# A change to a kernel

A Trainium2 kernel in raw Bass. Each change is traced through the code before it is run; then its result is given, and at the end why.

## The inputs

From the reference program:

~~~python
kernel_name = 'mk_vit_tower_cls_d4_tok_img256_r4_ffa447'
~~~

The reference program's inputs, by name, type and shape:

~~~text
x: float32 [2, 64, 128, 64]
cls_tok: float32 [1, 1, 64]
L0_tok_W: float32 [64, 1152]
L0_attn_x_mix: float32 [6, 64]
L0_attn_W_r: float32 [64, 64]
L0_attn_W_k: float32 [64, 64]
L0_attn_W_v: float32 [64, 64]
L0_attn_W_o: float32 [64, 64]
L0_attn_A_w: float32 [64, 64]
L0_attn_B_w: float32 [64, 64]
L0_attn_b_w: float32 [64]
L0_attn_A_a: float32 [64, 64]
L0_attn_B_a: float32 [64, 64]
L0_attn_b_a: float32 [64]
L0_attn_A_g: float32 [64, 128]
L0_attn_B_g: float32 [128, 64]
L0_attn_k_k: float32 [64]
L0_attn_k_a: float32 [64]
L0_attn_r_k: float32 [64]
L0_attn_gn_w: float32 [64]
L0_attn_gn_b: float32 [64]
L0_ffn_attention_mask: float32 [8, 1, 1, 1024]
L0_ffn_wr: float32 [64, 1]
L0_ffn_br: float32 [1]
L0_ffn_w1: float32 [64, 256]
L0_ffn_b1: float32 [256]
L0_ffn_w2: float32 [256, 64]
L0_ffn_b2: float32 [64]
L1_attn_Wq: float32 [64, 64]
L1_attn_bq: float32 [64]
L1_attn_Wk: float32 [64, 64]
L1_attn_bk: float32 [64]
L1_attn_Wv: float32 [64, 64]
L1_attn_bv: float32 [64]
L1_ffn_ln1_w: float32 [64]
L1_ffn_ln2_w: float32 [64]
L1_ffn_wq: float32 [64, 64]
L1_ffn_wk: float32 [32, 64]
L1_ffn_wv: float32 [32, 64]
L1_ffn_wo: float32 [64, 64]
L1_ffn_router_w: float32 [8, 64]
L1_ffn_w1: float32 [8, 170, 64]
L1_ffn_w2: float32 [8, 64, 170]
L1_ffn_w3: float32 [8, 170, 64]
L2_attn_w_qkv: float32 [192, 64]
L2_attn_w_proj: float32 [64, 64]
L2_attn_qn_w: float32 [2]
L2_attn_kn_w: float32 [2]
L2_ffn_router_w: float32 [32, 64]
L2_ffn_router_b: float32 [32]
L2_ffn_W1: float32 [32, 64, 16]
L2_ffn_b1: float32 [32, 16]
L2_ffn_W2: float32 [32, 16, 64]
L2_ffn_b2: float32 [32, 64]
L3_attn_wq: float32 [512, 65]
L3_attn_wv: float32 [512, 65]
L3_attn_wk: float32 [8, 64]
L3_attn_fanout_w: float32 [64, 65]
L3_attn_a2a: int32 [255]
L3_ffn_gate_w: float32 [64, 8]
L3_ffn_gate_b: float32 [8]
L3_ffn_w1: float32 [8, 64, 256]
L3_ffn_b1: float32 [8, 256]
L3_ffn_w2: float32 [8, 256, 64]
L3_ffn_b2: float32 [8, 64]
~~~

## The kernel

This version passes the check below. Parts that the changes do not touch are left out, as marked.

~~~python
from contextlib import ExitStack
import numpy as np
import concourse.bass as bass
from concourse import mybir
ALU = mybir.AluOpType
ACT = mybir.ActivationFunctionType
F32 = mybir.dt.float32
I32 = mybir.dt.int32
BF16 = mybir.dt.bfloat16
AX = mybir.AxisListType
B = 2
D = 64
SEQ = 1025
P = 114
NT = 9
T = B * NT
PADSEQ = P * NT
COLS = B * PADSEQ
GRP = 3 * P
NG = T // 3
LAST = P - 2
DECAY = -0.6065306597126334
MID = 56
# ... lines 24 to 27 left out
        self.eng, self.sem, self.n = eng, sem, 0
# ... lines 29 to 32 left out
def constants():
    c = {}
    ident = np.eye(128, dtype=np.float32)
    c["c_ident"] = ident
    c["c_ident2"] = np.concatenate([np.eye(64), np.eye(64)]).astype(np.float32)
# ... lines 38 to 41 left out
        for g in range(4):
            dft[g, slot, g] = (-np.sin(ang) if imag else np.cos(ang)) / 4.0
    dft = dft.reshape(72, 64)
    c["c_dft"] = dft.astype(np.float32)
    s = np.arange(P)[:, None]
# ... lines 47 to 54 stand in the diff
        lev.append(((s // (2 * l)) == (t // (2 * l))) & ((s // l) % 2 == 0) & ((t // l) % 2 == 1))
    halves = np.zeros((P, 8, 64), np.float32)
    for k, m in enumerate(lev[0:6] + [-lev[0].T.astype(np.float32), np.eye(P)]):
        halves[0:64, k] = m[0:64, 0:64]
        halves[64:P, k, 0:P - 64] = m[64:P, 64:P]
    c["c_halves"] = halves
    c["c_before"] = (t < s).astype(np.float32)
    rm = np.ones((P, 1), np.float32)
    rm[P - 1] = 0.0
    c["c_rowmask"] = rm
    fold = np.zeros((128, 240), np.float32)
# ... lines 66 to 100 left out
def bc(ap, n):
    return ap.unsqueeze(1).to_broadcast([ap.shape[0], n, ap.shape[1]])
# ... lines 103 to 107 left out
        self.ps = ctx.enter_context(nc.psum_tensor("ps", [128, 8, 512], F32))
        self.h = self.sb("h", [P, T, D])
        self.ident = self.sb("ident", [128, 128])
        self.written = nc.alloc_semaphore(name="out_written")
        self.sems = []
    def sb(self, name, shape, dt=F32, ctx=None):
        return (ctx or self.ctx).enter_context(self.nc.sbuf_tensor(name, shape, dt))
    def sem(self, name):
        self.sems.append(self.nc.alloc_semaphore(name=name))
        return self.sems[-1]
# ... lines 118 to 120 left out
            def _(pool):
                self.nc.clear_and_free_semaphores(self.sems)
# ... lines 123 to 125 left out
def transposes(nc, K, src, rows, cols, done, free=None):
# ... lines 127 to 135 left out
        ins = nc.tensor.transpose(K.ps[:, u // 3, (u % 3) * P:(u % 3 + 1) * P],
                                  x[:, 2 * u:2 * u + 2, :].rearrange("p a b -> p (a b)"), K.ident[0:P, 0:P])
        if u % 3 == 2:
            ins.then_inc(done, 1)
def layernorm_dve(nc, dve, link, x, out, tmp, st, var_ready, std_ready, eps=1e-5):
# ... lines 141 to 153 left out
def stage_embed(nc, K, A):
    with ExitStack() as ctx:
        sb = lambda n, s: K.sb("em_" + n, s, ctx=ctx)
        sem = lambda n: K.sem("em_" + n)
# ... lines 158 to 166 left out
        emb_ps, emb_sb, tr_ps, edge_ok = sem("emb_ps"), sem("emb_sb"), sem("tr_ps"), sem("edge_ok")
        h_ok = sem("h_ok")
        ps = K.ps
        x = A["x"]
        with nc.Block() as block:
            @block.sync
            def _(sp):
                W = A["L0_tok_W"].rearrange("(a g) (s c) -> g s a c", g=4, c=64)
# ... lines 175 to 181 left out
                sp.dma_start(K.ident[:], A["c_ident"]).then_inc(id_in, 16)
# ... lines 183 to 187 left out
            def _(act):
                for i in range(2):
                    act.wait_ge(wc_ps, i + 1)
                    nc.scalar.copy(Wc[:, :, 32 * i:32 * i + 32].rearrange("p l o -> p o l"),
                                   ps[:, 2 + i, :].rearrange("p (o l) -> p o l", l=16)).then_inc(wc_sb, 1)
                for g in range(NG):
                    act.wait_ge(tr_ps, g + 1)
                    nc.scalar.copy(K.h[:, 3 * g:3 * g + 3, :].rearrange("p a b -> p (a b)"),
                                   ps[0:P, g % 3, 0:192]).then_inc(h_ok, 1)
# ... lines 197 to 213 left out
            def _(pe):
# ... lines 215 to 220 left out
                def turn(g):
# ... lines 222 to 225 left out
                    ins.then_inc(tr_ps, 1)
                pe.wait_ge(wc_sb, 2)
                for b in range(2):
                    pe.wait_ge(x_in[b], 32)
                    pe.wait_ge(pad_ok, b + 1)
                    for l in range(16):
                        for half in range(2):
                            rows = slice(64 * half, 64 * half + 64)
# ... lines 234 to 248 left out
def stage_rwkv(nc, K, A):
    outer = ExitStack()
    with outer:
        sb = lambda n, s: K.sb("rw_" + n, s, ctx=outer)
        TM = sb("TM", [P, T, 384])
        pre = dict(rows=sb("rows", [P, 5, 64]), rel=sb("rel", [P, 2, P]), sums=sb("sums", [P, 2]),
                   mask4=sb("mask4", [P, 4, P]), half=sb("half", [P, 8, 64]),
                   scaled_in=K.sem("rw_scaled_in"), chunks_in=K.sem("rw_chunks_in"))
        rwkv_projections(nc, K, A, TM, pre)
        QT = sb("QT", [128, T, 3, P])
        BK = sb("BK", [P, T, 2, 64])
# ... lines 260 to 266 stand in the diff
        rwkv_output(nc, K, A, TM, O, bonus)
R_, K_, V_, G_, W_, A_ = (slice(64 * i, 64 * i + 64) for i in range(6))
def rwkv_projections(nc, K, A, TM, pre):
    with ExitStack() as ctx:
        sb = lambda n, s: K.sb("rp_" + n, s, ctx=ctx)
        sem = lambda n: K.sem("rp_" + n)
        ps, ident = K.ps, K.ident
        x2 = sb("x2", [P, T, 128])
        tmp = sb("tmp", [P, T, 64])
        st = sb("st", [P, 4, T])
        S = sb("S", [128, 2, PADSEQ + 1])
# ... lines 278 to 285 left out
        tr_ps, s_top, s_bot = sem("tr_ps"), sem("s_top"), sem("s_bottom")
# ... lines 287 to 290 left out
        with nc.Block() as block:
            @block.sync
            def _(sp):
                for half in range(2):
                    rows = slice(64 * half, 64 * half + 64)
                    for _, name, c, n in order:
                        sp.dma_start(WA[rows, c:c + n], A["L0_attn_" + name]).then_inc(w_in, 16)
                    with nc.allow_non_contiguous_dma(reason="six columns"):
                        sp.dma_start(mix[rows, :], A["L0_attn_x_mix"].rearrange("i d -> d i")).then_inc(mix_in, 16)
# ... lines 300 to 303 left out
                for i, n in enumerate(("b_w", "b_a", "k_k", "k_a", "r_k")):
                    sp.dma_start(pre["rows"][:, i, :], row(A["L0_attn_" + n], P)).then_inc(pre["scaled_in"], 16)
                sp.dma_start(pre["rel"][:], A["c_rel"]).then_inc(pre["scaled_in"], 16)
                sp.dma_start(pre["sums"][:], A["c_sums"]).then_inc(pre["scaled_in"], 16)
# ... lines 308 to 310 left out
            def _(pool):
                nc.gpsimd.memset(BB[:], 0.0).then_inc(z_ok, 1)
                pool.wait_ge(z_ok, 1)
                nc.gpsimd.memset(S[64:128, :, 0:1], 0.0).then_inc(z_ok, 1)
                pool.wait_ge(z_ok, 2)
                pool.wait_ge(x_ready, 1)
                nc.gpsimd.tensor_copy(x2[:, :, 64:128], x2[:, :, 0:64]).then_inc(x_twice, 1)
            @block.vector
            def _(dve):
# ... lines 320 to 328 left out
                for g in range(NG):
                    dve.wait_ge(tr_ps, g + 1)
# ... lines 331 to 336 left out
                for t in range(1, T, 2):
                    dve.wait_ge(tm_ps, t + 1)
                    nc.vector.tensor_copy(TM[:, t, :], ps[0:P, t % 8, 0:384]).then_inc(tm_dve, 1)
            @block.scalar
            def _(act):
                root_act(nc, act, st[:], var_ready, std_ready)
                for g in range(NG):
                    act.wait_ge(tr_ps, g + 1)
# ... lines 345 to 352 left out
                for t in range(0, T, 2):
                    act.wait_ge(tm_ps, t + 1)
                    nc.scalar.copy(TM[:, t, :], ps[0:P, t % 8, 0:384]).then_inc(tm_act, 1)
            @block.tensor
            def _(pe):
# ... lines 358 to 376 left out
                for t in range(T):
# ... lines 378 to 383 left out
                    c = slice(t * P, (t + 1) * P)
# ... lines 385 to 388 left out
def rwkv_scaled(nc, K, A, TM, QT, BK, Y, bonus, F, pre):
    with ExitStack() as ctx:
        sb = lambda n, s: K.sb("rs_" + n, s, ctx=ctx)
        sem = lambda n: K.sem("rs_" + n)
        ps, ident = K.ps, K.ident
        rows, rel, sums, c_in = pre["rows"], pre["rel"], pre["sums"], pre["scaled_in"]
        Bt, Kt = BK[:, :, 0], BK[:, :, 1]
        kk = sb("kk", [P, T, 64])
# ... lines 397 to 414 stand in the diff
            @block.vector
            def _(dve):
# ... lines 417 to 494 stand in the diff
        sb = lambda n, s: K.sb("rc_" + n, s, ctx=ctx)
        ps, ident = K.ps, K.ident
        sem = lambda n: K.sem("rc_" + n)
        M4 = sb("M4", [P, T, 4, P])
        XF = sb("XF", [P, T, P])
        mask4, half, c_in = pre["mask4"], pre["half"], pre["chunks_in"]
        sub, eye = half[:, 6], half[:, 7]
        flat = lambda a: a.rearrange("p a b -> p (a b)")
        LOW, HIGH, HB = slice(0, 64), slice(64, P), P - 64
        with ExitStack() as inner:
# ... lines 505 to 514 left out
            with nc.Block() as block:
# ... lines 516 to 575 left out
                def ident_add(dve, k):
# ... lines 577 to 580 left out
                    nc.vector.tensor_tensor(x, x, bc(eye, 12), ALU.add).then_inc(x0, 1)
# ... lines 582 to 610 left out
                def _(act):
                    for n in range(N):
                        act.wait_ge(t1_ps, n + 1)
                        if n >= GRPS:
                            act.wait_ge(dx_ps, n - GRPS + 1)
                        h = slice(0, P) if n < LAST else HIGH
                        nc.scalar.copy(flat(T1[h, n % GRPS]), ps[h, n % 4, 0:128]).then_inc(t1_sb, 1)
                @block.gpsimd
                def _(pool):
# ... lines 620 to 624 left out
                    for k in range(3):
# ... lines 626 to 631 left out
                        link(tt(NL[LOW, 0, s, :], M4[LOW, s, 0, LOW], bc(half[LOW, 1], 6), ALU.mult))
                        tt(NL[HIGH, 0, s, 0:HB], M4[HIGH, s, 0, HIGH], bc(half[HIGH, 1, 0:HB], 6),
                           ALU.mult).then_inc(nl_ok, 1)
                        pool.wait_ge(nl_ok, k + 1)
                    for lvl in range(1, len(LEVELS)):
                        if lvl >= 2:
                            pool.wait_ge(t1_ps, (lvl - 1) * GRPS)
                        link(tt(NL[LOW, lvl % 2], M4[LOW, :, 0, LOW], bc(half[LOW, lvl + 1], T), ALU.mult))
                        tt(NL[HIGH, lvl % 2, :, 0:HB], M4[HIGH, :, 0, HIGH], bc(half[HIGH, lvl + 1, 0:HB], T),
                           ALU.mult).then_inc(nl_ok, 1)
                        pool.wait_ge(nl_ok, lvl + 3)
                    pool.wait_ge(dx_ok, LAST)
# ... lines 644 to 654 stand in the diff
        with nc.Block() as block:
            @block.tensor
            def _(pe):
                for t in range(T):
                    ins = nc.tensor.matmul(ps[0:P, t // 6, (t % 6) * 64:(t % 6) * 64 + 64], M4[:, t, 2, :],
                                           TM[:, t, V_], start=True, stop=True)
                    if t % 6 == 5:
                        ins.then_inc(by_ps, 1)
                for g in range(NG):
                    pe.wait_ge(by_sb, g // 2 + 1)
                    if g >= 5:
                        pe.wait_ge(uz_sb, g - 4)
                    for t in range(3 * g, 3 * g + 3):
                        ins = nc.tensor.matmul(ps[0:P, 3 + g % 5, (t % 3) * 128:(t % 3) * 128 + 128], XF[:, t, :],
# ... lines 669 to 689 stand in the diff
                                lhs, rhs, start=(term == 0), stop=(term == (2 if c else 1)))
# ... lines 691 to 702 stand in the diff
                    for k in range(3):
                        ins = nc.tensor.transpose(ps[0:P, 5 + q, 128 * k:128 * k + 128], OF[:, q, k * P:(k + 1) * P],
                                                  ident[:])
                    ins.then_inc(ot_ps, 1)
            @block.scalar
            def _(act):
                for q in range(3):
                    act.wait_ge(by_ps, q + 1)
                    nc.scalar.copy(Y[:, 6 * q:6 * q + 6, 0:64],
                                   ps[0:P, q, 0:384].rearrange("p (a b) -> p a b", a=6)).then_inc(by_sb, 1)
# ... lines 713 to 718 stand in the diff
                for q in range(3):
                    act.wait_ge(ot_ps, q + 1)
# ... lines 721 to 741 stand in the diff
        sem = lambda n: K.sem("ro_" + n)
        ps = K.ps
        tmp = sb("tmp", [P, T, 64])
        on = sb("on", [P, T, 64])
# ... lines 746 to 750 left out
        c_in, chain, var_ready, std_ready = sem("c_in"), sem("chain"), sem("var"), sem("std")
        o_ok, tr_ps, tr_sb, y_ps = sem("o_ok"), sem("tr_ps"), sem("tr_sb"), sem("y_ps")
        with nc.Block() as block:
            @block.sync
            def _(sp):
                sp.dma_start(gn[:, 0, :], row(A["L0_attn_gn_w"], P)).then_inc(c_in, 16)
                sp.dma_start(gn[:, 1, :], row(A["L0_attn_gn_b"], P)).then_inc(c_in, 16)
                sp.wait_ge(z_ok, 1)
                for k in range(2):
                    sp.dma_start(Wo2[64 * k:64 * k + 64, 64 * k:64 * k + 64], A["L0_attn_W_o"]).then_inc(c_in, 16)
            @block.gpsimd
            def _(pool):
                nc.gpsimd.memset(Wo2[:], 0.0).then_inc(z_ok, 1)
            @block.vector
            def _(dve):
# ... lines 766 to 773 left out
                tt(on[:], on[:], TM[:, :, G_], ALU.mult).then_inc(o_ok, 1)
# ... lines 775 to 779 left out
            def _(act):
                root_act(nc, act, st[:], var_ready, std_ready)
                for q in range(3):
                    act.wait_ge(tr_ps, q + 1)
                    nc.scalar.copy(OT[:, q], ps[:, q, 0:GRP]).then_inc(tr_sb, 1)
            @block.tensor
            def _(pe):
                pe.wait_ge(o_ok, 1)
                pair_transposes(nc, K, on, tr_ps)
                pe.wait_ge(c_in, 64)
                for q in range(3):
                    pe.wait_ge(tr_sb, q + 1)
                    for k in range(3):
                        ins = nc.tensor.matmul(ps[0:P, 3 + q, 128 * k:128 * k + 128], OT[:, q, k * P:(k + 1) * P],
                                               Wo2[:], start=True, stop=True)
                    ins.then_inc(y_ps, 1)
def stage_depths(nc, K, A):
    KEEP = SEQ // 2 - 1
    with ExitStack() as ctx:
        sb = lambda n, s: K.sb("md_" + n, s, ctx=ctx)
        sem = lambda n: K.sem("md_" + n)
        ps = K.ps
        xn, tmp, st = sb("xn", [P, T, 64]), sb("tmp", [P, T, 64]), sb("st", [P, 4, T])
        wr = sb("wr", [P, 64])
        br = sb("br", [P, 1])
        before = sb("before", [P, P])
# ... lines 806 to 813 left out
        c_in, chain, var_ready, std_ready = sem("c_in"), sem("chain"), sem("var"), sem("std")
        x_ok, w_ok, tr_ps, tr_sb, row_ps, row_sb = (sem("x_ok"), sem("w_ok"), sem("tr_ps"), sem("tr_sb"),
                                                    sem("row_ps"), sem("row_sb"))
        hid_ps, hid_sb, y_ps, y_sb = sem("hid_ps"), sem("hid_sb"), sem("y_ps"), sem("y_sb")
        with nc.Block() as block:
            @block.sync
            def _(sp):
                sp.dma_start(wr[:], row(A["L0_ffn_wr"].rearrange("d o -> (d o)"), P)).then_inc(c_in, 16)
                sp.dma_start(br[:], row(A["L0_ffn_br"], P)).then_inc(c_in, 16)
                sp.dma_start(before[:], A["c_before"]).then_inc(c_in, 16)
                sp.dma_start(w1[:], A["L0_ffn_w1"]).then_inc(c_in, 16)
                sp.dma_start(w2[:], A["L0_ffn_w2"].rearrange("(k p) d -> p k d", p=128)).then_inc(c_in, 16)
                with nc.allow_non_contiguous_dma(reason="two columns"):
                    sp.dma_start(b1[:], A["L0_ffn_b1"].rearrange("(k p) -> p k", p=128)).then_inc(c_in, 16)
                sp.dma_start(b2[:], row(A["L0_ffn_b2"], 1)).then_inc(c_in, 16)
# ... lines 829 to 866 left out
            def _(act):
                root_act(nc, act, st[:], var_ready, std_ready)
                for g in range(NG):
                    act.wait_ge(tr_ps, g + 1)
                    nc.scalar.copy(XT[:, g * GRP:(g + 1) * GRP], ps[0:64, g, 0:GRP]).then_inc(tr_sb, 1)
# ... lines 872 to 880 left out
            def _(pe):
# ... lines 882 to 884 left out
                transposes(nc, K, lambda t: wc[:, t:t + 1].to_broadcast([P, P]), P, P, row_ps,
                           free=lambda g: pe.wait_ge(tr_sb, g + 1))
# ... lines 887 to 902 left out
def stage_linear(nc, K, A):
    H = 8
    with ExitStack() as ctx:
        sb = lambda n, s: K.sb("la_" + n, s, ctx=ctx)
        sem = lambda n: K.sem("la_" + n)
        ps = K.ps
        xn, tmp, st = sb("xn", [P, T, 64]), sb("tmp", [P, T, 64]), sb("st", [P, 4, T])
# ... lines 910 to 931 left out
        c_in, chain, var_ready, std_ready = sem("c_in"), sem("chain"), sem("var"), sem("std")
        x_ok, wt_ps, wt_sb, tr_ps, tr_sb = sem("x_ok"), sem("wt_ps"), sem("wt_sb"), sem("tr_ps"), sem("tr_sb")
# ... lines 934 to 945 left out
        with nc.Block() as block:
# ... lines 947 to 963 left out
            def _(pool):
                nc.gpsimd.memset(XE[:], 0.0).then_inc(ones_ok, 1)
                pool.wait_ge(ones_ok, 1)
                nc.gpsimd.memset(ones8[:], 1.0).then_inc(ones_ok, 1)
                pool.wait_ge(ones_ok, 2)
                nc.gpsimd.memset(v1[:, :, 128:129], 1.0).then_inc(ones_ok, 1)
                pool.wait_ge(ones_ok, 3)
                nc.gpsimd.memset(ve[:, 16:17], 1.0).then_inc(ones_ok, 1)
                pool.wait_ge(ones_ok, 4)
                nc.gpsimd.memset(XT[64:65, :], 1.0).then_inc(ones_ok, 1)
            @block.vector
            def _(dve):
# ... lines 976 to 980 left out
                for b in range(B):
                    dve.wait_ge(tr_sb, 3 * b + 3)
# ... lines 983 to 1006 left out
                tt(heads(D[:]), bc(gm[:], H), bcl(eye8, 16), ALU.mult).then_inc(d_ok, 1)
# ... lines 1008 to 1029 left out
                for b in range(B):
                    src = ps[:, 4, 8 * b:8 * b + 8].unsqueeze(1).to_broadcast([128, H, 8])
# ... lines 1032 to 1155 left out
def rms_dve(nc, dve, link, x, out, tmp, st, wrow, var_ready, std_ready, eps=1e-6):
# ... lines 1157 to 1163 left out
def stage_gqa(nc, K, A):
    with ExitStack() as ctx:
        x2 = K.sb("gq_x", [P, T, 64], ctx=ctx)
        W = ExpertWeights(K, ctx)
        gqa_attention(nc, K, A, x2, W)
        moe_top2(nc, K, A, x2, W)
class ExpertWeights:
    NE, FF = 8, 170
    HID = NE * FF
    NCH = -(-HID // 128)
    def __init__(self, K, ctx):
        self.rows = [min(128, self.HID - 128 * c) for c in range(self.NCH)]
        HID, NCH = self.HID, self.NCH
# ... lines 1177 to 1181 left out
    def inputs(self, K, ctx):
        HID, NCH = self.HID, self.NCH
# ... lines 1184 to 1195 left out
def gqa_attention(nc, K, A, x2, W):
    with ExitStack() as ctx:
        QT = K.sb("gq_QT", [99, 4, COLS], BF16, ctx=ctx)
# ... lines 1199 to 1207 left out
def gqa_prepare(nc, K, A, x2, Q6, QT, KT, V1, WoT, W):
    with ExitStack() as ctx:
        sb = lambda n, s, dt=F32: K.sb("ga_" + n, s, dt, ctx=ctx)
        sem = lambda n: K.sem("ga_" + n)
        ps = K.ps
        xh, tmp, st, st2 = sb("xh", [P, T, 64]), sb("tmp", [P, T, 64]), sb("st", [P, 4, T]), sb("st2", [P, 4, T])
# ... lines 1214 to 1224 left out
        c_in, chain, var_ready, std_ready = sem("c_in"), sem("chain"), sem("var"), sem("std")
        x_ok, wt_ps, wt_sb, tr_ps, tr_sb = sem("x_ok"), sem("wt_ps"), sem("wt_sb"), sem("tr_ps"), sem("tr_sb")
# ... lines 1227 to 1231 left out
        with nc.Block() as block:
# ... lines 1233 to 1253 left out
            def _(pool):
                nc.gpsimd.memset(WT[:], 0.0).then_inc(w_zero, 1)
                pool.wait_ge(w_zero, 1)
                nc.gpsimd.memset(WoT[:], 0.0).then_inc(w_zero, 1)
                pool.wait_ge(w_zero, 2)
                nc.gpsimd.memset(K6[:, :, :, 96:99], 1.0).then_inc(z_ok, 1)
                pool.wait_ge(z_ok, 1)
                nc.gpsimd.memset(Q6[:, :, :, 96:99], 0.0).then_inc(z_ok, 1)
                pool.wait_ge(z_ok, 2)
                nc.gpsimd.memset(V1[:], 1.0).then_inc(z_ok, 1)
# ... lines 1264 to 1304 left out
            def _(act):
# ... lines 1306 to 1309 left out
                for k in range(2):
                    rows = slice(64 * k, 64 * k + 64)
# ... lines 1312 to 1326 left out
            def _(pe):
# ... lines 1328 to 1342 left out
                for n in range(NTR):
# ... lines 1344 to 1348 left out
                    for j in range(3):
                        src = Q6[:, 3 * g + j, h] if h < 4 else K6[:, 3 * g + j, h - 4]
                        ins = nc.tensor.transpose(ps[0:99, n % 8, :].bitcast(BF16)[:, j * P:(j + 1) * P], src, identb[:])
                    ins.then_inc(t_ps, 1)
def gqa_maxima(nc, K, A, Q6, QT, KT, W):
    NH = 4
    with ExitStack() as ctx:
        sb = lambda n, s, dt=F32: K.sb("gm_" + n, s, dt, ctx=ctx)
        sem = lambda n: K.sem("gm_" + n)
        ps = K.ps
# ... lines 1359 to 1364 left out
        c_in, z_ok, chain, s_ps, max_ok, aug_ok, t_ps, t_act, t_dve = (
            sem("c_in"), sem("zeros"), sem("chain"), sem("s_ps"), sem("max_ok"), sem("aug_ok"), sem("t_ps"),
            sem("t_act"), sem("t_dve"))
# ... lines 1368 to 1378 left out
        with nc.Block() as block:
            @block.sync
            def _(sp):
                sp.dma_start(neg[:], A["c_negmask"]).then_inc(c_in, 16)
# ... lines 1383 to 1398 left out
            def _(dve):
# ... lines 1400 to 1403 left out
                for n in range(UNITS):
# ... lines 1405 to 1411 left out
                    nc.vector.tensor_tensor_reduce(out=junk[:, n % 8], in0=ps[0:P, b0 + i // 3, c:c + P], in1=neg[:],
                                                   scale=1.0, scalar=-3e38, op0=ALU.add, op1=ALU.max,
# ... lines 1414 to 1492 left out
def gqa_attend(nc, K, A, QT, KT, V1, WoT, x2):
# ... lines 1494 to 1504 left out
    with ExitStack() as ctx:
        sb = lambda n, s, dt=F32: K.sb("gt_" + n, s, dt, ctx=ctx)
        sem = lambda n: K.sem("gt_" + n)
        ps = K.ps
        PT = sb("PT", [P, 4, 2, GRP])
        Y = sb("Y", [128, 2, GRP])
        Yt = sb("Yt", [P, T, 4, 16])
        rec = sb("rec", [P, 2, 3, 4])
        YT = sb("YT", [128, 3, GRP])
        s_ps, exp_ok, mask_ok, av_ps, y_sb, yt_ps, y_ok = (sem("s_ps"), sem("exp_ok"), sem("mask_ok"), sem("av_ps"),
                                                           sem("y_sb"), sem("yt_ps"), sem("y_ok"))
        tr_ps, tr_sb, o_ps, chain = sem("tr_ps"), sem("tr_sb"), sem("o_ps"), sem("chain")
        with nc.Block() as block:
            @block.gpsimd
            def _(pool):
                for n, (b, c, j, hp) in enumerate(units):
                    if j >= 3 * c:
                        pool.wait_ge(exp_ok, n + 1)
                        d = PT[:, n % 4, :, 0:P]
                        nc.gpsimd.affine_select(out=d, in_=d, compare_op=ALU.is_ge, fill=0.0, base=0,
                                                pattern=[[0, 2], [1, P]], channel_multiplier=-1).then_inc(mask_ok, 1)
# ... lines 1526 to 1611 left out
def moe_top2(nc, K, A, x2, W):
    NE, HID, NCH, rows = W.NE, W.HID, W.NCH, W.rows
    KW = 96
    with ExitStack() as ctx:
        sb = lambda n, s, dt=F32: K.sb("mt_" + n, s, dt, ctx=ctx)
        sem = lambda n: K.sem("mt_" + n)
        ps = K.ps
        xf, tmp, st = sb("xf", [P, T, 128]), sb("tmp", [P, T, 64]), sb("st", [P, 4, T])
# ... lines 1620 to 1633 left out
        H = sb("H", [128, 4, GRP])
        OT = sb("OT", [128, 2, GRP])
        eye2 = sb("eye2", [128, 64])
        c_in, chain, var_ready, std_ready, pch = (sem("c_in"), sem("chain"), sem("var"), sem("std"),
                                                  sem("pool_chain"))
        x_ok, tr_ps, xa_sb, x_parts = sem("x_ok"), sem("tr_ps"), sem("xa_sb"), sem("x_parts")
# ... lines 1640 to 1646 left out
            def _(sp):
                sp.dma_start(lnw[:], row(A["L1_ffn_ln2_w"], P)).then_inc(c_in, 16)
                sp.dma_start(before8[:], A["c_before8"]).then_inc(c_in, 16)
                sp.dma_start(exf[:], A["c_expand"]).then_inc(c_in, 16)
            @block.gpsimd
            def _(pool):
                link = Chain(pool, pch)
                link(nc.gpsimd.memset(lp[:], 0.0))
                pool.wait_ge(c_in, 48)
                link(nc.gpsimd.tensor_copy(ex[:], exf[:]))
# ... lines 1657 to 1804 left out
        sb = lambda n, s, dt=F32: K.sb("pa_" + n, s, dt, ctx=ctx)
# ... lines 1806 to 1817 left out
        sb = lambda n, s, dt=F32: K.sb("pp_" + n, s, dt, ctx=ctx)
        sem = lambda n: K.sem("pp_" + n)
        ps = K.ps
        xn, tmp, st = sb("xn", [P, T, 64]), sb("tmp", [P, T, 64]), sb("st", [P, 4, T])
# ... lines 1822 to 1830 left out
        c_in, chain, var_ready, std_ready = sem("c_in"), sem("chain"), sem("var"), sem("std")
        x_ok, wt_ps, wt_sb, tr_ps, tr_sb, last_sb = (sem("x_ok"), sem("wt_ps"), sem("wt_sb"), sem("tr_ps"),
                                                     sem("tr_sb"), sem("last_sb"))
# ... lines 1834 to 1842 left out
            def _(sp):
                sp.dma_start(W3[:], A["L2_attn_w_qkv"].rearrange("(a o) d -> o a d", a=3)).then_inc(c_in, 16)
                sp.dma_start(wp[:], A["L2_attn_w_proj"]).then_inc(c_in, 16)
                sp.dma_start(qkw[:, 0], row(A["L2_attn_qn_w"], 128)).then_inc(c_in, 16)
                sp.dma_start(qkw[:, 1], row(A["L2_attn_kn_w"], 128)).then_inc(c_in, 16)
            @block.gpsimd
            def _(pool):
                nc.gpsimd.memset(zero[:], 0.0).then_inc(zero_ok, 1)
                nc.gpsimd.memset(V1[:], 1.0).then_inc(ones_ok, 1)
# ... lines 1852 to 1962 left out
def pairs_attend(nc, K, A, Q12, K12, V1, qk, Yt, YL):
    SCALE = float(np.float32(1.0 / np.sqrt(2)))
# ... lines 1965 to 1993 left out
    with ExitStack() as ctx:
        sb = lambda n, s, dt=F32: K.sb("pt_" + n, s, dt, ctx=ctx)
        sem = lambda n: K.sem("pt_" + n)
        ps = K.ps
        identb = sb("identb", [128, 128], BF16)
        keep = sb("keep", [128, 128])
        QT = sb("QT", [128, 2, 1024], BF16)
# ... lines 2001 to 2004 left out
        LP = sb("LP", [128, 2, 9, 96])
# ... lines 2006 to 2008 left out
        c_in, id_ok, turn_ps, turn_sb = sem("c_in"), sem("id_ok"), sem("turn_ps"), sem("turn_sb")
# ... lines 2010 to 2013 left out
            def _(sp):
                sp.dma_start(keep[:], A["c_keep"]).then_inc(c_in, 16)
# ... lines 2016 to 2168 left out
def pairs_project(nc, K, A, Yt, YL, wpT):
    with ExitStack() as ctx:
        sb = lambda n, s, dt=F32: K.sb("po_" + n, s, dt, ctx=ctx)
        sem = lambda n: K.sem("po_" + n)
        ps = K.ps
        YT = sb("YT", [64, 2, PADSEQ])
        yt_ps, yt_sb, last_ps, last_sb, o_ps = sem("yt_ps"), sem("yt_sb"), sem("last_ps"), sem("last_sb"), sem("o_ps")
        flat = YT[:].rearrange("p b t -> p (b t)")
# ... lines 2177 to 2197 left out
            def _(act):
                for g in range(4):
                    act.wait_ge(yt_ps, g + 1)
                    nc.scalar.copy(YT[:, g // 2, 512 * (g % 2):512 * (g % 2) + 512], ps[0:64, g, :]).then_inc(yt_sb, 1)
            @block.vector
            def _(dve):
                nc.vector.memset(YT[:, :, SEQ:PADSEQ], 0.0).then_inc(last_sb, 1)
                dve.wait_ge(last_ps, 1)
                nc.vector.tensor_copy(YT[:, :, SEQ - 1], ps[0:64, 4, 0:2]).then_inc(last_sb, 1)
                for g in range(NG):
                    dve.wait_ge(o_ps, g + 1)
                    hh = K.h[:, 3 * g:3 * g + 3, :].rearrange("p a b -> p (a b)")
                    nc.vector.tensor_tensor(hh, ps[0:P, (5 + g) % 8, 0:192], hh, ALU.add)
def routed(nc, K, A, pre, E, FF, names, capacity):
    BIG = 1e30
    HID = E * FF
    NCH = HID // 128
    rw, rb, w1n, b1n, w2n, b2n = names
    XR = 96
    RING = 8
    with ExitStack() as ctx:
        sb = lambda n, s, dt=F32: K.sb(pre + n, s, dt, ctx=ctx)
        sem = lambda n: K.sem(pre + n)
        ps = K.ps
        xo, tmp, st = sb("xo", [P, T, XR]), sb("tmp", [P, T, 64]), sb("st", [P, 4, T])
# ... lines 2223 to 2229 left out
        eye = sb("eye", [XR, E])
# ... lines 2231 to 2233 left out
        H = sb("H", [128, RING, GRP])
        OT = sb("OT", [128, 2, GRP])
        eye2 = sb("eye2", [128, 64])
        c_in, wz_ok, chain, var_ready, std_ready = sem("c_in"), sem("wz_ok"), sem("chain"), sem("var"), sem("std")
        x_ok, tr_ps, tr_sb, w1_ok, rw_ps, rw_sb = (sem("x_ok"), sem("tr_ps"), sem("tr_sb"), sem("w1_ok"),
                                                   sem("rw_ps"), sem("rw_sb"))
# ... lines 2240 to 2247 left out
            e_ok, le_ok, oh_ok, cum_ps = sem("e_ok"), sem("le_ok"), sem("oh_ok"), sem("cum_ps")
# ... lines 2249 to 2271 left out
            def _(pool):
                nc.gpsimd.memset(xo[:, :, 64:XR], 0.0).then_inc(z_ok, 1)
                pool.wait_ge(z_ok, 1)
                nc.gpsimd.memset(W1[64:XR], 0.0).then_inc(z_ok, 1)
                pool.wait_ge(z_ok, 2)
                nc.gpsimd.memset(b2[64:XR], 0.0).then_inc(z_ok, 1)
# ... lines 2278 to 2449 left out
        sb = lambda n, s, dt=F32: K.sb("ds_" + n, s, dt, ctx=ctx)
# ... lines 2451 to 2465 left out
        sb = lambda n, s, dt=F32: K.sb("dp_" + n, s, dt, ctx=ctx)
        sem = lambda n: K.sem("dp_" + n)
        ps = K.ps
        tmp, st = sb("tmp", [P, T, 64]), sb("st", [P, 4, T])
# ... lines 2470 to 2483 left out
        c_in, z_ok, chain, var_ready, std_ready = sem("c_in"), sem("zeros"), sem("chain"), sem("var"), sem("std")
# ... lines 2485 to 2506 left out
            def _(pool):
                nc.gpsimd.memset(XG1[64:65], 1.0).then_inc(z_ok, 1)
                pool.wait_ge(z_ok, 1)
                nc.gpsimd.memset(XG1[64:65, :, NSEL:SELP], 0.0).then_inc(z_ok, 1)
# ... lines 2511 to 2624 left out
            def _(sp):
                sp.dma_start(win[:], A["c_window"]).then_inc(c_in, 16)
                sp.dma_start(own[:], A["c_own"]).then_inc(c_in, 16)
# ... lines 2628 to 2683 left out
            def _(pool):
                for n, (u, k, m) in enumerate(groups):
                    if by[n] == "P":
                        if n >= RING:
                            pool.wait_ge(red_ps, n - RING + 1)
                        for q in range(4):
                            s = 64 * k + 16 * q + m
                            ins = nc.gpsimd.tensor_scalar(AD[:, n % RING, q], QH[:, u], KH[:, u, s:s + 1], None,
                                                          ALU.max)
                        ins.then_inc(ad_pool, 1)
# ... lines 2694 to 2742 left out
            def _(pool):
                nc.gpsimd.memset(YT[64:65], 1.0).then_inc(one_ok, 1)
# ... lines 2745 to 2764 left out
            def _(act):
                for g in range(NG):
                    act.wait_ge(s_ps, g + 1)
                    nc.scalar.activation(flat(sig, g), ps[0:P, g, 0:192], ACT.Sigmoid, scale=1.702).then_inc(sig_ok, 1)
                for g in range(NG):
                    act.wait_ge(tr_ps, g + 1)
                    nc.scalar.copy(YT[0:64, g * GRP:(g + 1) * GRP], ps[0:64, g, 0:GRP]).then_inc(tr_sb, 1)
            @block.vector
            def _(dve):
                nc.vector.tensor_tensor(K.h[:], K.h[:], xn[:, :, 0:64], ALU.add).then_inc(x_ok, 1)
                for g in range(NG):
                    dve.wait_ge(sig_ok, g + 1)
                    nc.vector.tensor_tensor(flat(y, g), ps[0:P, g, 0:192], flat(sig, g), ALU.mult).then_inc(y_ok, 1)
                dve.wait_ge(x_ok, 1)
                for g in range(NG):
                    dve.wait_ge(o_ps, g + 1)
                    nc.vector.tensor_tensor(flat(K.h, g), ps[0:P, g, 0:192], flat(K.h, g), ALU.add)
# ... lines 2782 to 2793 left out
            def _(sp):
                for b in range(B):
                    sp.dma_start(out[b, 0:8 * P, :].rearrange("(t p) d -> p t d", p=P),
                                 K.h[:, b * NT:b * NT + 8, :]).then_inc(written, 16)
                    sp.dma_start(out[b, 8 * P:SEQ, :], K.h[0:P - 1, b * NT + 8, :]).then_inc(written, 16)
                sp.wait_ge(written, 64)
# ... lines 2800 to 2814 left out
~~~

## The check

Each version is built for the chip and then run in the instruction-level simulator with its race detector on. The run must end, and the outputs must be finite and agree with the reference within bounds. A version can fail by a data race, a semaphore race, a deadlock, NaN or inf, wrong values, a read of memory that it has not written, or a refusal by the build. The simulator fills memory that was never written with NaN and refuses most reads of bytes that still belong to an earlier tile.

## Change 1, to the kernel above

~~~diff
--- before.py
+++ after.py
@@ -47,8 +47,8 @@
     t = np.arange(P)[None, :]
     mid = (s <= MID).astype(np.float64)
     rel = np.stack([(s <= t) - mid, (s < t) - mid], 1)
-    c["c_rel"] = rel.astype(np.float32)
-    c["c_sums"] = np.concatenate([s <= MID, s > MID], 1).astype(np.float32)
+    c["c_rel"] = (DECAY * rel).astype(np.float32)
+    c["c_sums"] = (DECAY * np.concatenate([s <= MID, s > MID], 1)).astype(np.float32)
     c["c_mask4"] = np.stack([-(s < t).astype(float), (s <= t), -(s < t).astype(float), (s <= t)], 1).astype(np.float32)
     lev = []
     for l in (1,) + LEVELS:
@@ -260,7 +260,7 @@
         Bt, Kt = BK[:, :, 0], BK[:, :, 1]
         Y = sb("Y", [P, T, 128])
         bonus = sb("bonus", [P, T])
-        F = sb("F", [64, T])
+        F = sb("F", [128, NT])
         rwkv_scaled(nc, K, A, TM, QT, BK, Y, bonus, F, pre)
         O = sb("O", [P, T, 64])
         rwkv_chunks(nc, K, A, TM, QT, Bt, Kt, Y, F, O, pre)
@@ -397,18 +397,19 @@
         tmp = sb("tmp", [P, T, 64])
         tmp2 = sb("tmp2", [P, T, 64])
         b_ = sb("b", [P, T, 64])
-        Rt = sb("Rt", [P, T, 64])
-        KK = sb("KK", [P, T, 64])
+        Rt2 = sb("Rt", [P, T, 2, 64])
+        KK2 = sb("KK", [P, T, 2, 64])
+        Rt, KK = Rt2[:, :, 0], KK2[:, :, 0]
         E1 = sb("E1", [P, T, 64])
         E2 = sb("E2", [P, T, 64])
         E3 = sb("E3", [P, T, 64])
         st = sb("st", [P, 4, T])
-        lm = sb("lm", [64, T, 2])
+        lm = sb("lm", [128, NT, 2])
         chain, achain = sem("chain"), sem("achain")
-        biased, gated, nsq, nroot, logw_ok, cum_ps = (sem("biased"), sem("gated"), sem("nsq"), sem("nroot"),
-                                                      sem("logw"), sem("cum_ps"))
-        e_ok, scaled, tr_ps, tr_act, tr_dve, lm_ps = (sem("exps"), sem("scaled"), sem("tr_ps"), sem("tr_act"),
-                                                      sem("tr_dve"), sem("lm_ps"))
+        w_bias, a_bias, gated, nsq, nroot, cum_ps = (sem("w_bias"), sem("a_bias"), sem("gated"), sem("nsq"),
+                                                     sem("nroot"), sem("cum_ps"))
+        e_ok, scaled, tr_ps, tr_sb, lm_ps = sem("exps"), sem("scaled"), sem("tr_ps"), sem("tr_sb"), sem("lm_ps")
+        kk_twice, r_twice = sem("kk_twice"), sem("r_twice")
         f_sum, f_ok = sem("f_sum"), sem("f_ok")
         flat = lambda a: a.rearrange("p a b -> p (a b)")
         with nc.Block() as block:
@@ -417,78 +418,81 @@
                 link = Chain(dve, chain)
                 tt, stt = nc.vector.tensor_tensor, nc.vector.scalar_tensor_tensor
                 dve.wait_ge(c_in, 112)
-                tt(TM[:, :, W_], TM[:, :, W_], bc(rows[:, 0], T), ALU.add).then_inc(biased, 1)
-                tt(TM[:, :, A_], TM[:, :, A_], bc(rows[:, 1], T), ALU.add).then_inc(biased, 1)
+                tt(TM[:, :, W_], TM[:, :, W_], bc(rows[:, 0], T), ALU.add).then_inc(w_bias, 1)
                 link(tt(kk[:], TM[:, :, K_], bc(rows[:, 2], T), ALU.mult))
                 link(tt(tmp[:], kk[:], kk[:], ALU.mult))
                 nc.vector.tensor_reduce(st[:, 0, :], tmp[:], AX.X, ALU.add).then_inc(nsq, 1)
                 dve.wait_ge(gated, 2)
-                nc.vector.tensor_scalar(TM[:, :, W_], TM[:, :, W_], DECAY, None, ALU.mult).then_inc(logw_ok, 1)
+                link(stt(tmp2[:], TM[:, :, A_], -1.0, bc(rows[:, 3], T), ALU.add, ALU.mult))
+                link(stt(TM[:, :, K_], tmp2[:], 1.0, TM[:, :, K_], ALU.add, ALU.mult))
                 dve.wait_ge(nroot, 1)
                 link(nc.vector.tensor_scalar(st[:, 1, :], st[:, 1, :], 1e-12, None, ALU.max))
                 link(nc.vector.reciprocal(st[:, 2, :], st[:, 1, :]))
                 link(tt(kk[:], kk[:], bcl(st[:, 2, :], 64), ALU.mult))
+                dve.wait_ge(e_ok, 1)
+                tt(KK, kk[:], E3[:], ALU.mult).then_inc(scaled, 1)
+                dve.wait_ge(e_ok, 2)
+                tt(Rt, TM[:, :, R_], E1[:], ALU.mult).then_inc(scaled, 1)
                 link(tt(b_[:], kk[:], TM[:, :, A_], ALU.mult))
-                link(stt(tmp[:], TM[:, :, A_], -1.0, bc(rows[:, 3], T), ALU.add, ALU.mult))
-                link(stt(TM[:, :, K_], tmp[:], 1.0, TM[:, :, K_], ALU.add, ALU.mult))
+                dve.wait_ge(e_ok, 3)
+                tt(Bt, b_[:], E2[:], ALU.mult).then_inc(scaled, 1)
+                tt(Kt, TM[:, :, K_], E2[:], ALU.mult).then_inc(scaled, 1)
+                dve.wait_ge(lm_ps, 1)
+                link(nc.vector.tensor_copy(flat(lm[:]), ps[:, 6, 0:2 * NT]))
+                link(nc.vector.tensor_copy(F[:], lm[:, :, 1]))
+                tt(F[:, 0:NT - 1], lm[:, 0:NT - 1, 1], lm[:, 1:NT, 0], ALU.add).then_inc(f_sum, 1)
                 link(tt(tmp[:], TM[:, :, K_], bc(rows[:, 4], T), ALU.mult))
                 link(tt(tmp2[:], tmp[:], TM[:, :, R_], ALU.mult))
                 link(nc.vector.tensor_reduce(bonus[:], tmp2[:], AX.X, ALU.add))
-                dve.wait_ge(e_ok, 3)
-                tt(KK[:], kk[:], E3[:], ALU.mult).then_inc(scaled, 1)
-                tt(Rt[:], TM[:, :, R_], E1[:], ALU.mult).then_inc(scaled, 1)
-                tt(Bt, b_[:], E2[:], ALU.mult).then_inc(scaled, 1)
-                tt(Kt, TM[:, :, K_], E2[:], ALU.mult).then_inc(scaled, 1)
-                dve.wait_ge(scaled, 4)
-                nc.vector.tensor_scalar(Y[:, :, 64:128], KK[:], -1.0, None, ALU.mult)
-                dve.wait_ge(lm_ps, 1)
-                link(nc.vector.tensor_copy(flat(lm[:]), ps[0:64, 6, 0:2 * T]))
-                link(nc.vector.tensor_copy(F[:], lm[:, :, 1]))
-                for b in range(2):
-                    tt(F[:, b * NT:b * NT + NT - 1], lm[:, b * NT:b * NT + NT - 1, 1],
-                       lm[:, b * NT + 1:b * NT + NT, 0], ALU.add).then_inc(f_sum, 1)
-                for t in range(1, T, 2):
-                    dve.wait_ge(tr_ps, t + 1)
-                    nc.vector.tensor_copy(QT[:, t].rearrange("p a b -> p (a b)"),
-                                          ps[:, t % 4, 0:GRP]).then_inc(tr_dve, 1)
+            @block.gpsimd
+            def _(pool):
+                pool.wait_ge(c_in, 112)
+                nc.gpsimd.tensor_tensor(TM[:, :, A_], TM[:, :, A_], bc(rows[:, 1], T), ALU.add).then_inc(a_bias, 1)
+                pool.wait_ge(scaled, 1)
+                nc.gpsimd.tensor_copy(KK2[:, :, 1], KK).then_inc(kk_twice, 1)
             @block.scalar
             def _(act):
-                act.wait_ge(biased, 2)
+                act.wait_ge(w_bias, 1)
                 nc.scalar.activation(TM[:, :, W_], TM[:, :, W_], ACT.Sigmoid).then_inc(gated, 1)
+                act.wait_ge(a_bias, 1)
                 nc.scalar.activation(TM[:, :, A_], TM[:, :, A_], ACT.Sigmoid).then_inc(gated, 1)
                 act.wait_ge(nsq, 1)
                 nc.scalar.activation(st[:, 1, :], st[:, 0, :], ACT.Sqrt).then_inc(nroot, 1)
+                three = lambda a: flat(a[:]).rearrange("p (a b) -> p a b", a=3)
+                act.wait_ge(cum_ps, 3)
+                nc.scalar.activation(three(E3), ps[0:P, 3:6, 0:384], ACT.Exp).then_inc(e_ok, 1)
                 act.wait_ge(cum_ps, 6)
-                three = lambda a: flat(a[:]).rearrange("p (a b) -> p a b", a=3)
                 nc.scalar.activation(three(E1), ps[0:P, 0:3, 0:384], ACT.Exp).then_inc(e_ok, 1)
                 nc.scalar.activation(three(E2), ps[0:P, 0:3, 0:384], ACT.Exp, scale=-1.0).then_inc(e_ok, 1)
-                nc.scalar.activation(three(E3), ps[0:P, 3:6, 0:384], ACT.Exp).then_inc(e_ok, 1)
-                act.wait_ge(f_sum, 2)
+                act.wait_ge(scaled, 2)
+                nc.scalar.copy(Rt2[:, :, 1], Rt).then_inc(r_twice, 1)
+                for t in range(T):
+                    act.wait_ge(tr_ps, t + 1)
+                    nc.scalar.copy(flat(QT[:, t]), ps[:, t % 4, 0:GRP]).then_inc(tr_sb, 1)
+                nc.scalar.activation(Y[:, :, 64:128], KK, ACT.Identity, scale=-1.0)
+                act.wait_ge(f_sum, 1)
                 nc.scalar.activation(F[:], F[:], ACT.Exp).then_inc(f_ok, 1)
-                for t in range(0, T, 2):
-                    act.wait_ge(tr_ps, t + 1)
-                    nc.scalar.copy(QT[:, t].rearrange("p a b -> p (a b)"), ps[:, t % 4, 0:GRP]).then_inc(tr_act, 1)
             @block.tensor
             def _(pe):
                 pe.wait_ge(c_in, 112)
-                pe.wait_ge(logw_ok, 1)
-                for m in range(2):
+                pe.wait_ge(gated, 1)
+                for m in (1, 0):
                     for q in range(3):
                         nc.tensor.matmul(ps[0:P, 3 * m + q, 0:384], rel[:, m, :], TM[:, 6 * q:6 * q + 6, W_],
                                          start=True, stop=True).then_inc(cum_ps, 1)
-                for t in range(T):
-                    ins = nc.tensor.matmul(ps[0:64, 6, 2 * t:2 * t + 2], TM[:, t, W_], sums[:], start=True, stop=True)
+                for c in range(NT):
+                    for b in range(2):
+                        ins = nc.tensor.matmul(ps[64 * b:64 * b + 64, 6, 2 * c:2 * c + 2], TM[:, b * NT + c, W_],
+                                               sums[:], start=True, stop=True)
                 ins.then_inc(lm_ps, 1)
+                pe.wait_ge(kk_twice, 1)
+                pe.wait_ge(r_twice, 1)
                 pe.wait_ge(scaled, 4)
                 for t in range(T):
                     if t >= 4:
-                        pe.wait_ge(tr_dve if t % 2 else tr_act, (t - 4) // 2 + 1)
-                    for j, src in enumerate((KK, Rt)):
-                        for h in range(2):
-                            nc.tensor.matmul(ps[64 * h:64 * h + 64, t % 4, j * P:(j + 1) * P], src[:, t, :],
-                                             ident[0:P, 0:P], start=True, stop=True)
-                    ins = nc.tensor.transpose(ps[:, t % 4, 2 * P:3 * P], BK[:, t].rearrange("p a b -> p (a b)"),
-                                              ident[0:P, 0:P])
+                        pe.wait_ge(tr_sb, t - 3)
+                    for j, src in enumerate((KK2, Rt2, BK)):
+                        ins = nc.tensor.transpose(ps[:, t % 4, j * P:(j + 1) * P], flat(src[:, t]), ident[0:P, 0:P])
                     ins.then_inc(tr_ps, 1)
 def rwkv_chunks(nc, K, A, TM, QT, Bt, Kt, Y, F, O, pre):
     with ExitStack() as ctx:
@@ -644,11 +648,13 @@
                     link(nc.gpsimd.tensor_copy(XF[LOW, :, LOW], XC[LOW, :, 1, :]))
                     link(nc.gpsimd.tensor_copy(XF[HIGH, :, HIGH], XC[HIGH, :, 1, 0:HB]))
         UZ = sb("UZ", [P, T, 128])
-        GI = sb("GI", [64, T, 64])
-        HF = sb("HF", [64, T, 64])
-        R2 = sb("R2", [64, T, P])
-        M = sb("M", [64, T, 64])
+        GI = sb("GI", [128, NT, 64])
+        HF = sb("HF", [128, NT, 64])
+        R2 = sb("R2", [128, NT, P])
+        M = sb("M", [128, NT, 64])
         OF = sb("OF", [128, 3, GRP])
+        eye = sb("eye", [128, 64])
+        eye_ok, hf_sb = sem("eye"), sem("hf_sb")
         of_sb, ot_ps = sem("of_sb"), sem("ot_ps")
         by_ps, by_sb, uz_ps, uz_sb = sem("bv_ps"), sem("bv_sb"), sem("uz_ps"), sem("uz_sb")
         g_ps, g_sb, m_ps, m_sb, o_ps = sem("g_ps"), sem("g_sb"), sem("m_ps"), sem("m_sb"), sem("o_ps")
@@ -669,21 +675,31 @@
                                                Y[:, t, :], start=True, stop=True)
                     ins.then_inc(uz_ps, 1)
                 pe.wait_ge(uz_sb, NG)
-                for t in range(T):
-                    if t >= 4:
-                        pe.wait_ge(g_sb, 3 * (t - 3))
-                    o = ps[0:64, t % 4, :]
-                    z = UZ[:, t, 64:128]
-                    nc.tensor.matmul(o[:, 0:64], z, Bt[:, t], start=True, stop=True)
-                    nc.tensor.matmul(o[:, 64:128], Bt[:, t], UZ[:, t, 0:64], start=True, stop=False)
-                    nc.tensor.matmul(o[:, 64:128], Kt[:, t], TM[:, t, V_], start=False, stop=True)
-                    nc.tensor.matmul(o[:, 128:128 + P], z, M4[:, t, 1, :], start=True, stop=True).then_inc(g_ps, 1)
-                pe.wait_ge(g_sb, 3 * T)
+                for c in range(NT):
+                    if c >= 4:
+                        pe.wait_ge(g_sb, c - 3)
+                        pe.wait_ge(hf_sb, c - 3)
+                    both = [(b * NT + c, ps[64 * b:64 * b + 64, c % 4, :]) for b in range(2)]
+                    for t, o in both:
+                        nc.tensor.matmul(o[:, 0:64], UZ[:, t, 64:128], Bt[:, t], start=True, stop=True)
+                    for t, o in both:
+                        nc.tensor.matmul(o[:, 64:128], Bt[:, t], UZ[:, t, 0:64], start=True, stop=False,
+                                         skip_group_check=True)
+                    for t, o in both:
+                        nc.tensor.matmul(o[:, 64:128], Kt[:, t], TM[:, t, V_], start=False, stop=True,
+                                         skip_group_check=True)
+                    for t, o in both:
+                        ins = nc.tensor.matmul(o[:, 128:128 + P], UZ[:, t, 64:128], M4[:, t, 1, :], start=True,
+                                               stop=True)
+                    ins.then_inc(g_ps, 1)
+                pe.wait_ge(g_sb, NT)
+                pe.wait_ge(hf_sb, NT)
                 def outputs(c):
                     for term in range(3 if c else 2):
                         for t in (c, NT + c):
+                            r = slice(64 * (t // NT), 64 * (t // NT) + 64)
                             lhs, rhs = ((UZ[:, t, 0:64], M4[:, t, 1, :]), (TM[:, t, V_], M4[:, t, 3, :]),
-                                        (M[:, t, :], R2[:, t, :]))[term]
+                                        (M[r, c, :], R2[r, c, :]))[term]
                             pair = t // 2
                             ins = nc.tensor.matmul(
                                 ps[64 * (t % 2):64 * (t % 2) + 64, pair // 3, (pair % 3) * P:(pair % 3 + 1) * P],
@@ -691,12 +707,13 @@
                     return ins
                 outputs(0)
                 for c in range(1, NT - 1):
+                    pe.wait_ge(m_sb, c)
                     for b in range(2):
-                        pe.wait_ge(m_sb, 2 * c + b - 1)
-                        nc.tensor.matmul(ps[0:64, 4 + b, 0:64], GI[:, b * NT + c, :], M[:, b * NT + c, :],
-                                         start=True, stop=True).then_inc(m_ps, 1)
+                        r = slice(64 * b, 64 * b + 64)
+                        ins = nc.tensor.matmul(ps[r, 4, 0:64], GI[r, c, :], M[r, c, :], start=True, stop=True)
+                    ins.then_inc(m_ps, 1)
                     outputs(c)
-                pe.wait_ge(m_sb, 2 * (NT - 1))
+                pe.wait_ge(m_sb, NT - 1)
                 outputs(NT - 1).then_inc(o_ps, 1)
                 for q in range(3):
                     pe.wait_ge(of_sb, q + 1)
@@ -713,6 +730,11 @@
                 for g in range(NG):
                     act.wait_ge(uz_ps, g + 1)
                     nc.scalar.copy(flat(UZ[:, 3 * g:3 * g + 3, :]), ps[0:P, 3 + g % 5, 0:384]).then_inc(uz_sb, 1)
+                for c in range(NT):
+                    act.wait_ge(g_ps, c + 1)
+                    act.wait_ge(g_sb, c + 1)
+                    nc.scalar.activation(HF[:, c, :], ps[:, c % 4, 64:128], ACT.Identity,
+                                         scale=F[:, c:c + 1]).then_inc(hf_sb, 1)
                 act.wait_ge(o_ps, 1)
                 for q in range(3):
                     nc.scalar.copy(OF[:, q], ps[:, q, 0:GRP]).then_inc(of_sb, 1)
@@ -721,21 +743,23 @@
                     nc.scalar.copy(flat(O[:, 6 * q:6 * q + 6, :]), ps[0:P, 5 + q, 0:384])
             @block.vector
             def _(dve):
-                for t in range(T):
-                    dve.wait_ge(g_ps, t + 1)
-                    o = ps[0:64, t % 4, :]
-                    nc.vector.tensor_tensor(GI[:, t, :], o[:, 0:64], ident[0:64, 0:64], ALU.add).then_inc(g_sb, 1)
-                    nc.vector.tensor_scalar(HF[:, t, :], o[:, 64:128], F[:, t:t + 1], None, ALU.mult).then_inc(g_sb, 1)
-                    nc.vector.tensor_tensor(R2[:, t, :], o[:, 128:128 + P], QT[0:64, t, 1, :], ALU.add).then_inc(g_sb, 1)
-                dve.wait_ge(g_sb, 3 * T)
-                for b in range(2):
-                    nc.vector.tensor_copy(M[:, b * NT + 1, :], HF[:, b * NT, :]).then_inc(m_sb, 1)
+                nc.vector.tensor_tensor(eye[:], ident[:, 0:64], ident[:, 64:128], ALU.add).then_inc(eye_ok, 1)
+                dve.wait_ge(eye_ok, 1)
+                for c in range(NT):
+                    dve.wait_ge(g_ps, c + 1)
+                    o = ps[:, c % 4, :]
+                    nc.vector.tensor_tensor(GI[:, c, :], o[:, 0:64], eye[:], ALU.add)
+                    for b in range(2):
+                        r = slice(64 * b, 64 * b + 64)
+                        ins = nc.vector.tensor_tensor(R2[r, c, :], o[r, 128:128 + P], QT[r, b * NT + c, 1, :], ALU.add)
+                    ins.then_inc(g_sb, 1)
+                dve.wait_ge(g_sb, NT)
+                dve.wait_ge(hf_sb, NT)
+                nc.vector.tensor_copy(M[:, 1, :], HF[:, 0, :]).then_inc(m_sb, 1)
                 for c in range(1, NT - 1):
-                    for b in range(2):
-                        t = b * NT + c
-                        dve.wait_ge(m_ps, 2 * c + b - 1)
-                        nc.vector.scalar_tensor_tensor(M[:, t + 1, :], ps[0:64, 4 + b, 0:64], F[:, t:t + 1],
-                                                       HF[:, t, :], ALU.mult, ALU.add).then_inc(m_sb, 1)
+                    dve.wait_ge(m_ps, c)
+                    nc.vector.scalar_tensor_tensor(M[:, c + 1, :], ps[:, 4, 0:64], F[:, c:c + 1], HF[:, c, :],
+                                                   ALU.mult, ALU.add).then_inc(m_sb, 1)
 def rwkv_output(nc, K, A, TM, O, bonus):
     with ExitStack() as ctx:
         sb = lambda n, s: K.sb("ro_" + n, s, ctx=ctx)
~~~

### Trace

1. Hunks in diff order.
- Constants: `c_rel` and `c_sums` are multiplied by `DECAY`.
- `F` goes from [64, T] to [128, NT].
- `rwkv_scaled` buffers: `Rt2` and `KK2` are [P, T, 2, 64], `lm` is [128, NT, 2], and the semaphores are renamed or added.
- `rwkv_scaled` body: DVE order changes, a Pool block appears, ACT takes all `QT` copies and the `Y` negation, and PE uses m order (1, 0), stacked `lm` and three transposes per t (banks 0-3).
- `rwkv_chunks`: `GI`, `HF`, `R2` and `M` are stacked on 128 partitions, `eye`, `eye_ok` and `hf_sb` are new, the PE loop runs over c, ACT makes `HF`, and DVE makes `GI`, `R2` and `M`.

2. Is `DECAY` applied exactly once? The DVE multiply of `TM[:, :, W_]` is gone, along with `logw_ok`. `TM[..W_]` then holds the plain sigmoid, and its printed readers are the `rel` and `sums` matmuls, both against scaled constants. -0.6065*(rel) summed over s equals the old sum. The other printed `TM` readers take V_, G_, R_, K_, A_. Applied once.

3. PE start in `rwkv_scaled`. `pe.wait_ge(gated, 1)`: both increments come from ACT, a strict FIFO, and the W sigmoid is first, so value 1 means W. The first three matmuls (m=1) fill banks 3, 4, 5 and raise `cum_ps` to 3. ACT then reads `ps[0:P, 3:6]` into E3 while PE writes banks 0, 1, 2 and then bank 6. The banks are disjoint. At 6, E1 and E2 read banks 0-2. `e_ok` is 1 for E3, 2 for E1, 3 for E2, and DVE waits 1 before E3, 2 before E1, 3 before E2. Each number names the right buffer.

4. DVE order. `tmp2 = (A-1)*k_a` needs the A sigmoid, covered by `gated` 2. The in-place K update comes after `kk`, which read K and was linked. `KK` reads `kk` after its link, `Rt` uses E1, `b_` is linked before `Bt`, and `Kt` reads the linked K. `scaled` counts KK 1, Rt 2, Bt 3, Kt 4, all from DVE. `bonus` uses K and R later through linked `tmp` and `tmp2`. The old `tmp` reader, the reduce, is finished because `nroot` depends on `nsq`. Every same-engine read after write has its link.

5. Could these engines wait on one another forever? ACT: `w_bias`, `a_bias` (Pool, needing only `c_in`), `nsq` (DVE issues it before `gated` 2), `cum_ps`, `scaled` 2 (needs `e_ok` 2, already raised), `tr_ps`, `f_sum`. PE: `gated`, then `kk_twice`, `r_twice`, `scaled` 4. DVE: `lm_ps` follows its own `scaled` 4 and depends on PE work placed before the transposes. `f_sum` needs no ACT transpose copy. The graph has no cycle.

6. Pool: the A bias touches columns A_ only, while DVE writes W_ and reads K_. The copy `KK2[:, :, 1]` follows `scaled` 1. Both operands are SBUF, so the PSUM ban is not met, and each core reads only its own partitions, so core skew does not matter.

7. Transposes. Are banks 0-3 free? `r_twice` is raised by an ACT copy issued after E3, E1 and E2, so all exp reads are over. t=0..3 use banks 0..3; t=4 waits `tr_sb` >= 1, t=10 waits 7, t=17 waits 14, each the copy of t-4. Sources: `flat(KK2[:, t])` is [P, 128], giving 128 output rows, with slot 0 from DVE and slot 1 from Pool; `Rt2` slot 1 is from ACT. QT j=0 and j=1 hold duplicates on 0-63 and 64-127 as before, and j=2 is BK unchanged. Columns end at 342, within 512.

8. `Y[:, :, 64:128] = -KK` on ACT: ACT has already waited `scaled` 2, so KK is written. Its readers are in a later Block. The activation has SBUF operands, and `scale=-1.0` gives the sign.

9. `lm`: for c=0, b=1 the output is `ps[64:128, 6, 0:2]` from `TM[:, 9]`; the last is `ps[64:128, 6, 16:18]` from tile 17. All 128 rows by 18 columns are written before DVE reads `0:2 * NT`. `F` column 8 comes from the linked copy and columns 0-7 from the add; both are ordered before `f_sum`, and Exp waits 1. Stacked by b, `F[64b + d, c]` equals the old `F[d, 9b + c]`.

10. The rebound name `eye`. `sub, eye = half[:, 6], half[:, 7]` is used by `ident_add` with `bc(eye, 12)`, and `eye = sb("eye", ...)` rebinds it in the same function. The rebind stands after the `inner` stack and its Block are left, so the closure ran with the old value. After it, the only printed use is `eye[:]` in the DVE GI add. DVE writes it from `ident[:, 0:64] + ident[:, 64:128]`: row p has its one at p mod 64. `eye_ok` guards it.

11. Accumulation in the c loop. For b=0 the group is in quadrants 0-1 of bank c%4, for b=1 in quadrants 2-3. The b=1 `start=True` at columns 64:128 falls between b=0's start and its `start=False`. The Trainium skill's PSUM page says first_mm clears bits only in the bank times the quadrants written, so b=0's bits survive. The later `start=True` at columns 128:242 comes after both groups have ended and clears no data. The sum is intact.

12. Bank reuse and readers. c=0..3 take banks 0..3; c=4 waits `g_sb` 1 and `hf_sb` 1, c=8 waits 5 and 5. DVE reads bank c after `g_ps` c+1; ACT waits `g_sb` c+1 before reading the same bank, so they never share it. `g_sb` rides on the last R2 in DVE's FIFO, which covers GI and the first R2. Both totals reach 9, matching the `NT` waits. `uz_sb` NG frees banks 3-7 beforehand.

13. Operands. `R2[r]` takes PSUM rows 64:128 and QT rows 64:128 with one SBUF tensor input. QT j=1 rows 64-127 are the copy of Rt, settled in step 7. `HF` uses scale `F[:, c:c+1]`, [128, 1], written in the earlier Block.

14. Recurrence. `m_sb` is 1 after `M[:, 1]`. c=1: PE waits 1, `m_ps` becomes 1, DVE writes M[:, 2], `m_sb` 2. c=4: waits 4. c=7: waits 7, `m_sb` becomes 8, and the last wait is NT-1 = 8. Bank 4 is rewritten only after the DVE read that raised `m_sb`. Could b=0 (row tile 0) and b=1 (row tile 64) collide in bank 4? They write quadrants 0-1 and 2-3; the PSUM page's measured collision between row tiles is one bank times one quadrant. The quoted guide is stricter about a shared bank, which leaves some doubt. Matmuls complete in program order, so the single increment covers both.

15. `outputs(c)`: `M[r, c]` and `R2[r, c]` start on the same partition. c=1 gives t=1 in bank 0 and t=10 in bank 1; c=8 gives t=8 in bank 1 and t=17 in bank 2. The two groups are always in different banks, and M[:, 0] is never read.

16. Space: `Rt2` and `KK2` add 9216 bytes in `rwkv_scaled`, where the visible total is about 133 KB; the chunk buffers shrink. Semaphores grow by three.

17. Weighing: no ordering, count or index was found broken. The riskiest access is the pair of row-tile matmuls into `ps[r, 4, 0:64]`, closed by `r = slice(64 * b, 64 * b + 64)`, which keeps their quadrants apart; next is the interleaved accumulation of step 11. The forecast is a pass.

Verdict before the run: it passes the check (chance of passing: 87 in 100).

### Result

The version passed the check.

## Why change 1 passed

A near version failed with a data race:

~~~text
RaceCondition: Single-core race (core 0)
WRITE(rs_tmp) without proper synchronization with prior op READ(rs_tmp) which is DVE instruction #51, but this WRITE is only synchronized with DVE instructions through #50.
Prior Instruction I-535 : DVE TensorReduce wait:S[rs_chain]>=2 out=[dt.float32@rs_st_set:[[72, 114], [1, 18]]] in=[dt.float32@rs_tmp_set:[[1152, 114], [64, 18], [1, 64]]] op=AluOpType.add axis=AxisListType.X  update:S[rs_nsq]++1
[cut]
~~~

From that version to this one:

~~~diff
--- before.py
+++ after.py
@@ -424,6 +424,6 @@
                 nc.vector.tensor_reduce(st[:, 0, :], tmp[:], AX.X, ALU.add).then_inc(nsq, 1)
                 dve.wait_ge(gated, 2)
-                link(stt(tmp[:], TM[:, :, A_], -1.0, bc(rows[:, 3], T), ALU.add, ALU.mult))
-                link(stt(TM[:, :, K_], tmp[:], 1.0, TM[:, :, K_], ALU.add, ALU.mult))
+                link(stt(tmp2[:], TM[:, :, A_], -1.0, bc(rows[:, 3], T), ALU.add, ALU.mult))
+                link(stt(TM[:, :, K_], tmp2[:], 1.0, TM[:, :, K_], ALU.add, ALU.mult))
                 dve.wait_ge(nroot, 1)
                 link(nc.vector.tensor_scalar(st[:, 1, :], st[:, 1, :], 1e-12, None, ALU.max))
~~~

The place most open to a break is the reuse of scratch `tmp` on the vector engine. `nc.vector.tensor_reduce(st[:, 0, :], tmp[:], AX.X, ALU.add).then_inc(nsq, 1)` reads it outside the link chain; its own increment goes to `nsq`. The next wait, `dve.wait_ge(gated, 2)`, counts two sigmoids that ACT runs before its wait on `nsq`, so it says nothing about the reduce.

The near version wrote `tmp[:]` right there. Its message names the pair: the WRITE(rs_tmp) is synchronized only through DVE #50, while the read is #51, the TensorReduce updating `rs_nsq`. The passing version writes `tmp2[:]`, which nothing earlier in the block touches. `tmp` is next written for `bonus`, after `dve.wait_ge(nroot, 1)`; ACT raises `nroot` only after `act.wait_ge(nsq, 1)`. The rewrite of `tmp2` there follows a linked read.

In the kernel before the change the write to `tmp[:]` stood after the `nroot` wait, which protected it. The deciding rule, that a write on the vector engine needs a wait or an explicit drain covering an earlier read even on the same engine, comes from the message. The DVE page states staleness without a semaphore only for read after write; whether this write-after-read would harm a chip is not run.

The trace in hindsight. The forecast was right. Step 4 decided it: `tmp2` takes the early write, and the reduce "is finished because `nroot` depends on `nsq`" before `tmp` is written again. It did not stress that `gated` 2 leaves the reduce uncovered. Step 4 relies on `Chain`, whose body is mostly left out, and step 10 on left-out calls of `ident_add`. The pass settles for the simulator the interleaved groups of step 11 and the shared bank 4 of step 14; the stricter guide sentence on row tiles stays open for the chip, not run.

To carry over. When vector instructions are moved ahead of a wait, check for each scratch buffer they write that the remaining waits cover its last reader, also on the same engine, and not merely the producer of the new inputs.
